# Transformer block: modulated norms, windowed self-attention, top-k cross-attention, gated MLP

A Trainium2 kernel in raw Bass, and a series of changes to it. Each change is traced through the code, then its result is given.

The kernel runs as a chain of `nc.Block`s: modulation from `cond`, keys, queries and values, self-attention, the `w_so` and `w_q` block, cross-attention, and a last block with the output projection and the gated MLP. The shifted input stays in SBUF in `xs`, while heads travel between blocks through DRAM tensors such as `qs_d`, `os_d` and `oc_d`. SP issues the loads and stores, Tensor multiplies and transposes into PSUM, Scalar and Vector empty PSUM, and Pool takes parts of the norms and splits. Most of the order inside a block comes from semaphores that `set_to_one` raises by one, so that `at(count)` asks for `count + 1`. In three blocks SP then raises `s_begun`, for which the other engines wait before their first work.

## The inputs

The reference program's inputs, by name, type and shape:

~~~text
x: float32 [4, 512, 256]
cond_1024: float32 [4, 256]
ctx_1024: float32 [4, 1601, 256]
L0_xcond_w_ada: float32 [256, 2304]
L0_xcond_b_ada: float32 [2304]
L0_xcond_w_qkv: float32 [256, 768]
L0_xcond_b_qkv: float32 [768]
L0_xcond_w_so: float32 [256, 256]
L0_xcond_b_so: float32 [256]
L0_xcond_w_q: float32 [256, 256]
L0_xcond_b_q: float32 [256]
L0_xcond_w_kv: float32 [256, 512]
L0_xcond_b_kv: float32 [512]
L0_xcond_w_co: float32 [256, 256]
L0_xcond_b_co: float32 [256]
L0_xcond_w_m1: float32 [256, 2048]
L0_xcond_b_m1: float32 [2048]
L0_xcond_w_m2: float32 [1024, 256]
L0_xcond_b_m2: float32 [256]
~~~

## The kernel

This version passes the check below. Parts that the changes do not touch are left out, as marked.

~~~python
from contextlib import ExitStack
import concourse.bass as bass
from concourse import mybir
F32 = mybir.dt.float32
BF16 = mybir.dt.bfloat16
ALU = mybir.AluOpType
ACT = mybir.ActivationFunctionType
AX_X = mybir.AxisListType.X
P = 128
HEADS = 16
HD = 16
TOPK = 16
SHIFT = 64
COMBO = 6
PARTS = 3
KROWS = COMBO * HD
BROWS = KROWS + PARTS
LOWEST = -3.4028234663852886e38
BIG = 2.0 ** 100
EPS = 1e-6
def build(nc, x, cond, ctx, w_ada, b_ada, w_qkv, b_qkv, w_so, b_so, w_q, b_q, w_kv, b_kv,
          w_co, b_co, w_m1, b_m1, w_m2, b_m2, out):
    B, L, C = x.shape
    LC = ctx.shape[1]
    HID = w_m2.shape[0]
    KC = C // P
    NT = L // P
    NK = -(-LC // P)
    KLAST = LC - (NK - 1) * P
    U = B * HEADS
    PAIRS = U // 2
    NMOD = w_ada.shape[1] // P
    QSCALE = float(HD) ** -0.5
    HC = HID // P
    with ExitStack() as top:
# ... lines 36 to 39 left out
        def sbuf(stack, name, shape, dt=F32):
            return stack.enter_context(nc.sbuf_tensor(unique(name), shape, dt))
        def psum(stack, name, shape, dt=F32):
            return stack.enter_context(nc.psum_tensor(unique(name), shape, dt))
        fresh = []
        def sem(stack, name):
            fresh.append(stack.enter_context(nc.semaphore(unique(name))))
            return fresh[-1]
        def set_to_one(eng):
            for s in fresh:
                eng.sem_inc(s, 1)
            fresh.clear()
        s_begun = top.enter_context(nc.semaphore("s_begun"))
        def at(count):
            return count + 1
        s_held = top.enter_context(nc.semaphore("s_held"))
        qs_d = nc.dram_tensor("qs_d", [U * HD, COMBO, L], BF16)
        ks_d = nc.dram_tensor("ks_d", [U * HD, COMBO, L], BF16)
        vs_d = nc.dram_tensor("vs_d", [U, P, NT * HD], F32)
        qc_d = nc.dram_tensor("qc_d", [U * HD, COMBO, L], BF16)
        kc_d = nc.dram_tensor("kc_d", [U * HD, COMBO, LC], BF16)
        vc_d = nc.dram_tensor("vc_d", [U, P, NK * HD], F32)
        os_d = nc.dram_tensor("os_d", [2, U * HD, L], F32)
        oc_d = nc.dram_tensor("oc_d", [2, 2, U * HD, L], F32)
# ... lines 64 to 71 left out
        GT = 512 // P
        NG = -(-NK // GT)
# ... lines 74 to 87 left out
        bvs = sbuf(early, "bvs", [1, C])
        bvc = sbuf(early, "bvc", [1, C])
        cs = sbuf(early, "cs", [P, NK, C])
        s_we, s_c = (sem(early, n) for n in ("s_we", "s_c"))
        with ExitStack() as s:
            wa = sbuf(s, "wa", [P, KC, NMOD * P])
            bac = sbuf(s, "bac", [P, NMOD])
            bar = sbuf(s, "bar", [1, NMOD * P])
            condT = sbuf(s, "condT", [P, KC, B])
            sl = sbuf(s, "sl", [P, KC, B])
            slb = sbuf(s, "slb", [P, KC, B, P])
            psM = psum(s, "psM", [P, 512 // B, B])
            psG = [psum(s, f"psG{k}", [P, 512]) for k in range(2)]
            s_x, s_w, s_sl, s_slb = (sem(s, n) for n in ("s_x", "s_w", "s_sl", "s_slb"))
            s_one, s_id, s_m, s_mc, s_g, s_gc = (sem(s, n) for n in
                                                 ("s_one", "s_id", "s_m", "s_mc", "s_g", "s_gc"))
            block = s.enter_context(nc.Block())
            @block.sync
            def _(sp):
                set_to_one(sp)
                for k in range(KC):
                    sp.dma_start(condT[:, k, :], cond[:, k * P:(k + 1) * P].rearrange("b p -> p b"),
                                 allow_slow_non_contiguous=True).then_inc(s_w, 16)
                sp.dma_start(bac[:, :], b_ada.rearrange("(n p) -> p n", p=P),
                             allow_slow_non_contiguous=True).then_inc(s_w, 16)
                sp.dma_start(bar[:, :], b_ada.rearrange("(o n) -> o n", o=1)).then_inc(s_w, 16)
                sp.dma_start(wa[:, :, :], w_ada.rearrange("(k p) n -> p k n", p=P)).then_inc(s_w, 16)
                for b in range(B):
                    sp.dma_start(xs[:, b, 0:NT - 1, :],
                                 x[b, SHIFT:L - SHIFT, :].rearrange("(t p) c -> p t c", p=P)).then_inc(s_x, 16)
                    sp.dma_start(xs[0:SHIFT, b, NT - 1, :], x[b, L - SHIFT:L, :]).then_inc(s_x, 16)
                    sp.dma_start(xs[SHIFT:P, b, NT - 1, :], x[b, 0:SHIFT, :]).then_inc(s_x, 16)
                load_context(sp, 0, cs, s_c)
                sp.dma_start(wkv[:, :, :], w_kv.rearrange("(k p) n -> p k n", p=P)).then_inc(s_we, 16)
                sp.dma_start(bk[:, :], column(b_kv[0:C]), allow_slow_non_contiguous=True).then_inc(s_we, 16)
                sp.dma_start(bvc[:, :], row(b_kv[C:2 * C])).then_inc(s_we, 16)
                sp.dma_start(wqkv[:, :, :], w_qkv.rearrange("(k p) n -> p k n", p=P)).then_inc(s_we, 16)
                sp.dma_start(bqk[:, :], column(b_qkv[0:2 * C]), allow_slow_non_contiguous=True).then_inc(s_we, 16)
                sp.dma_start(bvs[:, :], row(b_qkv[2 * C:3 * C])).then_inc(s_we, 16)
                sp.wait_ge(s_x, at(48 * B))
            @block.gpsimd
            def _(pool):
                nc.gpsimd.memset(ident[:, :], 0.0).then_inc(s_id, 1)
                nc.gpsimd.memset(mhalf[:, :], -0.5)
                pool.wait_ge(s_id, at(1))
                nc.gpsimd.affine_select(out=ident[:, :], in_=ident[:, :], compare_op=ALU.not_equal,
                                        fill=1.0, base=0, pattern=[[-1, P]],
                                        channel_multiplier=1).then_inc(s_id, 1)
                pool.wait_ge(s_id, at(2))
                nc.gpsimd.tensor_copy(identb[:, :], ident[:, :]).then_inc(s_id, 1)
                nc.gpsimd.tensor_scalar(negbig[:, :], ident[:, :], -BIG, None, ALU.mult).then_inc(s_id, 1)
            @block.scalar
            def _(act):
                act.wait_ge(s_w, at(16 * (KC + 3)))
                nc.scalar.activation(sl[:, :, :], condT[:, :, :], ACT.Silu).then_inc(s_sl, 1)
            @block.vector
            def _(dve):
                nc.vector.memset(ones[:, :], 1.0).then_inc(s_one, 1)
                dve.wait_ge(s_sl, at(1))
                dve.wait_ge(s_one, at(1))
                for k in range(KC):
                    for b in range(B):
                        nc.vector.tensor_scalar(slb[:, k, b, :], ones[:, :], sl[:, k, b:b + 1], None,
                                                ALU.mult).then_inc(s_slb, 1)
                dve.wait_ge(s_m, at(1))
                for b in range(B):
                    nc.vector.tensor_tensor(modT[:, :, b], psM[:, 0:NMOD, b], bac[:, :], ALU.add).then_inc(s_mc, 1)
                dve.wait_ge(s_mc, at(B))
                for part in (1, 4, 7):
                    m = modT[:, part * KC:(part + 1) * KC, :]
                    nc.vector.tensor_scalar(m, m, 1.0, None, ALU.add).then_inc(s_mc, 1)
                for n in range(3 * B):
                    dve.wait_ge(s_g, at(n + 1))
                    nc.vector.tensor_copy(gate[:, n // B, n % B, :], psG[n % 2][:, 0:C]).then_inc(s_gc, 1)
            @block.tensor
            def _(pe):
                pe.wait_ge(s_sl, at(1))
                for n in range(NMOD):
                    for k in range(KC):
                        mm = nc.tensor.matmul(psM[:, n, :], wa[:, k, n * P:(n + 1) * P], sl[:, k, :],
                                              start=(k == 0), stop=(k == KC - 1))
                mm.then_inc(s_m, 1)
                pe.wait_ge(s_slb, at(KC * B))
                for n in range(3 * B):
                    g, b = n // B, n % B
                    cols = slice((3 * g + 2) * C, (3 * g + 3) * C)
                    if n >= 2:
                        pe.wait_ge(s_gc, at(n - 1))
                    nc.tensor.matmul(psG[n % 2][:, 0:C], ones[0:1, :], bar[:, cols], start=True, stop=False)
                    for k in range(KC):
                        mm = nc.tensor.matmul(psG[n % 2][:, 0:C], slb[:, k, b, :], wa[:, k, cols],
                                              start=False, stop=(k == KC - 1))
                    mm.then_inc(s_g, 1)
        def norm_buffers(s):
            t = {}
            t["st"] = sbuf(s, "st", [P, NT, 6])
            t["mv"] = sbuf(s, "mv", [P, NT, 2])
            t["ve"] = sbuf(s, "ve", [P, NT])
            t["rs"] = sbuf(s, "rs", [P, NT])
# ... lines 187 to 191 left out
            return t
        def norm_vector(dve, t, b, added=None, n=None):
            for w in range(NT):
                if added is not None:
# ... lines 196 to 204 left out
            for w in range(NT):
                nc.vector.tensor_scalar(t["xn"][:, w, :], xs[:, b, w, :], t["mv"][:, w, 0:1],
                                        t["rs"][:, w:w + 1], ALU.subtract, ALU.mult).then_inc(t["xnorm"], 1)
        def norm_pool(pool, t, b):
            pool.wait_ge(t["aggr"], at(NT * (b + 1)))
            pool.wait_ge(t["xnorm"], at(NT * b))
            pool.sem_inc(s_held, 1)
            nc.gpsimd.tensor_scalar(t["ve"][:, :], t["mv"][:, :, 1], EPS, None, ALU.add).then_inc(t["var"], 1)
            pool.wait_ge(t["var"], at(b + 1))
            nc.gpsimd.tensor_tensor(t["rs"][:, :], t["ve"][:, :], mhalf[:, :], ALU.pow).then_inc(t["rstd"], 1)
        def norm_tensor(pe, t, b):
            pe.wait_ge(t["hready"], at(KC * b))
            for w in range(NT):
                pe.wait_ge(t["xnorm"], at(NT * b + w + 1))
                for k in range(KC):
                    nc.tensor.transpose(t["psX"][k][:, w * P:(w + 1) * P], t["xn"][:, w, k * P:(k + 1) * P],
                                        ident[:, :]).then_inc(t["turned"], 1)
        def norm_scalar(act, t, b, which, used, uses):
            act.wait_ge(t["turned"], at(KC * NT * (b + 1)))
# ... lines 224 to 259 left out
        def split_pool(pool, t, b, J, j, n, up):
            R, Pt = t["R"][j % 2], t["Pt"][j % 2]
            last = PARTS - 1 if up else 0
            pool.wait_ge(t["part2"], at(J * b + j + 1))
            nc.gpsimd.tensor_tensor(Pt[:, last, 0:n], R[:, 0:n], Pt[:, 1, 0:n], ALU.subtract).then_inc(t["part3"], 1)
# ... lines 265 to 285 left out
        def add_vector(dve, t, n, y, b, w, which, first=False):
            dve.wait_ge(t["summed"], at(n + 1))
            if not first:
                dve.wait_ge(t["added"], at(n - 1))
            nc.vector.tensor_tensor(t["tmp"][y][:, :], t["psV"][y][:, 0:C],
                                    gate[:, which, bass.ds(b, 1), :], ALU.mult).then_inc(t["gated"], 1)
            dve.wait_ge(t["gated"], at(n + 1))
            xt = xs[:, b, w, :]
            nc.vector.tensor_tensor(xt, xt, t["tmp"][y][:, :], ALU.add).then_inc(t["added"], 1)
# ... lines 295 to 312 left out
        def head_major(ap):
            return ap.rearrange("p (h d) -> p h d", d=HD)
        with ExitStack() as s:
# ... lines 316 to 326 left out
            JC = KC * NG
            J = JC + 2 * KC
            NV = NK + NT
# ... lines 330 to 342 left out
            def _(sp):
                def body(b, more):
                    if more:
                        sp.wait_ge(s_turned, at(JC * (b + 1)))
                        sp.sem_inc(s_held, 1)
                        load_context(sp, b + 1, cs, s_c)
                    for j in range(JC):
                        split_sync(sp, f, b, J, j, width[j], kc_d, j % KC, (j // KC) * GT * P, False)
                    sp.wait_ge(s_vc, at(NV * b + NK))
                    sp.sem_inc(s_held, 1)
                    sp.dma_start(vc_d[bass.ds(b * HEADS, HEADS), :, :].rearrange("h p n -> p h n"),
                                 vhc[:, :, :, :].rearrange("p h w d -> p h (w d)")).then_inc(s_vcd, 16)
                    for j in range(JC, J):
                        split_sync(sp, f, b, J, j, L, qs_d if isq[j] else ks_d, j % KC, 0, isq[j])
                    sp.wait_ge(s_vc, at(NV * (b + 1)))
                    sp.sem_inc(s_held, 1)
                    sp.dma_start(vs_d[bass.ds(b * HEADS, HEADS), :, :].rearrange("h p n -> p h n"),
                                 vhs[:, :, :, :].rearrange("p h w d -> p h (w d)")).then_inc(s_vsd, 16)
                set_to_one(sp)
                sp.sem_inc(s_begun, 1)
                batches(sp, body)
                for k in range(2):
                    sp.wait_ge(f["parted"][k], at(16 * PARTS * B * J // 2))
                sp.wait_ge(s_vcd, at(16 * B))
                sp.wait_ge(s_vsd, at(16 * B))
            @block.gpsimd
            def _(pool):
                pool.wait_ge(s_begun, 1)
                nc.gpsimd.memset(vhc[KLAST // 32 * 32:P, :, NK - 1, :], 0.0).then_inc(s_z, 1)
                pool.wait_ge(s_z, at(1))
                with pool.Fori(0, B) as b:
                    norm_pool(pool, t, b)
                    for j in range(J):
                        split_pool(pool, f, b, J, j, width[j], isq[j])
            @block.vector
            def _(dve):
                dve.wait_ge(s_begun, 1)
                def copies(b, start):
                    if not start:
                        dve.wait_ge(s_v, at(NV * (b - 1) + NK))
                    for g in range(NG):
                        for k in range(KC):
                            dve.wait_ge(s_turned, at(JC * b + KC * g + k + 1))
                            nc.vector.tensor_copy(cT[:, k, g * GT * P:g * GT * P + gw[g]],
                                                  psX[k][:, 0:gw[g]]).then_inc(s_ct, 1)
                def body(b, more):
                    norm_vector(dve, t, b)
                    for j in range(JC):
                        split_vector(dve, f, b, J, j, width[j], False)
                    if more:
                        copies(b + 1, False)
                    for j in range(JC, J):
                        split_vector(dve, f, b, J, j, L, isq[j])
                dve.wait_ge(s_we, at(96))
                nc.vector.tensor_scalar(bqks[:, 0:KC], bqk[:, 0:KC], QSCALE, None, ALU.mult).then_inc(s_bs, 1)
                nc.vector.tensor_copy(bqks[:, KC:2 * KC], bqk[:, KC:2 * KC]).then_inc(s_bs, 1)
                copies(0, True)
                batches(dve, body)
            @block.scalar
            def _(act):
                act.wait_ge(s_begun, 1)
                act.wait_ge(s_we, at(96))
                act.wait_ge(s_bs, at(2))
                act.wait_ge(s_z, at(1))
                with act.Fori(0, B) as b:
                    for j in range(JC):
                        split_scalar(act, f, b, J, j, width[j], bk[:, j % KC:j % KC + 1], 1.0)
                        if j == 0:
                            act.wait_ge(s_vcd, at(16 * b))
                        for kt in beside(j):
                            act.wait_ge(s_v, at(NV * b + kt + 1))
                            nc.scalar.copy(vhc[0:rows[kt], :, kt, :],
                                           head_major(psV[kt % 2][0:rows[kt], 0:C])).then_inc(s_vc, 1)
                        if j == JC - 3:
                            norm_scalar(act, t, b, 0, s_v, NV)
                    for j in range(JC, J):
                        i = j - JC
                        split_scalar(act, f, b, J, j, L, bqks[:, i:i + 1], QSCALE if isq[j] else 1.0)
                        if j == JC:
                            act.wait_ge(s_vsd, at(16 * b))
                        for m in beside(j):
                            act.wait_ge(s_v, at(NV * b + m + 1))
                            nc.scalar.copy(vhs[:, :, m - NK, :], head_major(psV[m % 2][:, 0:C])).then_inc(s_vc, 1)
            @block.tensor
            def _(pe):
                pe.wait_ge(s_begun, 1)
                def context_transposes(b, start):
                    pe.wait_ge(s_c, at(32 * (b + 1)))
                    if not start:
                        pe.wait_ge(t["hready"], at(KC * b))
                    for g in range(NG):
                        for k in range(KC):
                            pe.wait_ge(s_ct, at(JC * b if g == 0 else JC * b + KC * (g - 1) + k + 1))
                            for kt in range(g * GT, min(NK, (g + 1) * GT)):
                                r = rows[kt]
                                tr = nc.tensor.transpose(psX[k][:, (kt - g * GT) * P:(kt - g * GT) * P + r],
                                                         cs[0:r, kt, k * P:(k + 1) * P], ident[0:r, 0:r])
                            tr.then_inc(s_turned, 1)
                def values(b, m, r, bias, lhs, rhs):
                    pe.wait_ge(s_vc, at(NV * b if m < 2 else NV * b + m - 1))
                    nc.tensor.matmul(psV[m % 2][0:r, 0:C], ones[0:1, 0:r], bias, start=True, stop=False)
                    for k in range(KC):
                        mm = nc.tensor.matmul(psV[m % 2][0:r, 0:C], lhs(k), rhs(k), start=False, stop=(k == KC - 1))
                    mm.then_inc(s_v, 1)
                def body(b, more):
                    for j in range(JC):
# ... lines 449 to 497 left out
        with ExitStack() as s:
            G = 4
            NG = U // G
            LOADS = 3
            NS = 4
            Q = [sbuf(s, f"Q{k}", [P, G * L], BF16) for k in range(NS)]
            K = [sbuf(s, f"K{k}", [P, G * L], BF16) for k in range(NS)]
            V = [sbuf(s, f"V{k}", [P, G, NT * HD]) for k in range(NS)]
            VO = [sbuf(s, f"VO{k}", [P, G * NT, 4 * HD]) for k in range(NS)]
            W = sbuf(s, "W", [P, 2, L])
            OL = [sbuf(s, f"OL{y}", [4 * HD, L]) for y in range(2)]
# ... lines 509 to 529 left out
            def _(sp):
                set_to_one(sp)
                def load(g, k):
                    rows = bass.ds(g * (G * HD), G * HD)
                    for dst, src in ((K[k], ks_d), (Q[k], qs_d)):
                        sp.dma_start(dst[0:KROWS, :].rearrange("r (u l) -> r u l", l=L),
                                     src[rows, :, :].rearrange("(u d) c l -> (d c) u l", d=HD)).then_inc(s_ld[k], 16)
                    sp.dma_start(V[k][:, :, :], vs_d[bass.ds(g * G, G), :, :].rearrange("u p n -> p u n")
                                 ).then_inc(s_ld[k], 16)
                def body(g, k, i, left):
                    for r in range(G // 2):
                        n = g * 2 + r
                        sp.wait_ge(s_ol, at(n + 1))
                        sp.sem_inc(s_held, 1)
                        for z in range(2):
                            sp.dma_start(os_d[z, bass.ds(n * 2 * HD, 2 * HD), :],
                                         OL[r][z * 2 * HD:(z + 1) * 2 * HD, :]).then_inc(s_st[r], 16)
                    if left == NS:
                        load(g + NS, k)
                    if left == NS - 1:
                        for r in range(G // 2):
                            sp.wait_ge(s_st[r], at(32 * (HEADS // G)))
                        divide_sync(sp, o, 0, os_d)
                for k in range(NS):
                    load(k, k)
                groups(sp, body)
                for r in range(G // 2):
                    sp.wait_ge(s_st[r], at(32 * NG))
            @block.gpsimd
            def _(pool):
                def front(g, k, i, left):
                    y = k % 2
                    pool.wait_ge(s_ld[k], at(16 * LOADS * (i + 1)))
                    pool.sem_inc(s_held, 1)
                    for r in range(2):
                        vo = VO[k][:, :, :].rearrange("p (u w) n -> p u w n", w=NT)[:, r:G:2, :, r * HD:(r + 1) * HD]
                        v = V[k][:, r:G:2, :].rearrange("p u (w d) -> p u w d", d=HD)
                        nc.gpsimd.tensor_copy(vo, v).then_inc(s_vo, 1)
                    pool.wait_ge(s_mx, at(G * (g + 1)))
                    parts_of_minus(pool, s_chain, 5 * g, mx[y][:, :], nm[:, :], r1[:, :],
                                   [mp[y][:, :, a] for a in range(PARTS)])
                pool.wait_ge(s_set, at(4 * NS))
                groups(pool, front)
            @block.vector
            def _(dve):
                beside_v = [(VO[k][:, :, :].rearrange("p (u w) n -> p u w n", w=NT)[:, r:G:2, :, :], 2 + r)
                            for k in range(NS) for r in range(2)]
                set_ones(dve, s_set, K, [VO[k][:, :, :] for k in range(NS)],
                         [v[:, :, :, c * HD:(c + 1) * HD] for v, c in beside_v])
                def maxima_into_q(g, k):
                    dve.wait_ge(s_mt, at(g + 1))
                    nc.vector.tensor_copy(Q[k][KROWS:BROWS, :], psT[0:PARTS, :]).then_inc(s_qb, 1)
                def front(g, y):
                    for j in range(G):
                        dve.wait_ge(s_sc, at(G * g + j + 1))
                        nc.vector.tensor_reduce(mx[y][:, j * NT:(j + 1) * NT],
                                                psS[j % 2][:, :].rearrange("p (w k) -> p w k", k=P),
                                                AX_X, ALU.max).then_inc(s_mx, 1)
                def body(g, k, i, left):
                    if left >= 2:
                        front(g + 2, k % 2)
                    if left:
                        maxima_into_q(g + 1, (k + 1) % NS)
                front(0, 0)
                front(1, 1)
                maxima_into_q(0, 0)
                groups(dve, body)
                for k in range(KC):
                    divide_vector(dve, o, 0, k)
            @block.scalar
            def _(act):
                def body(g, k, i, left):
                    for j in range(G):
                        n = g * G + j
                        act.wait_ge(s_pv, at(G * g if j < 2 else n - 1))
                        act.wait_ge(s_b, at(n + 1))
                        nc.scalar.activation(W[:, j % 2, :], psB[j % 2][:, :], ACT.Exp).then_inc(s_e, 1)
                        if j % 2:
                            r = j // 2
                            act.wait_ge(s_pv, at(n + 1))
                            act.wait_ge(s_st[r], at(32 * g))
                            nc.scalar.copy(OL[r][:, :], psO[r][0:4 * HD, :]).then_inc(s_ol, 1)
                groups(act, body)
# ... lines 613 to 668 left out
        def cross_attention():
            NS = 4
            LOADS = 3
            NW = 4
            assert NS * NK % NW == 0
            NCH = 16
            RUN = -(-LC // NCH)
            LCE = LC + LC % 2
            CROWS = KROWS + 1 + PARTS
            OWN = NT - 1
            FT = 5
            RT = 5
            rows = [min(P, LC - kt * P) for kt in range(NK)]
            with ExitStack() as s:
                Q = [sbuf(s, f"Q{k}", [P, L], BF16) for k in range(NS)]
                K = [sbuf(s, f"K{k}", [P, LC], BF16) for k in range(NS)]
                V = [sbuf(s, f"V{k}", [P, NK, HD]) for k in range(NS)]
                VO = [sbuf(s, f"VO{k}", [P, NK, 2 * HD]) for k in range(NS)]
                W = sbuf(s, "W", [P, NW, L])
                OL = [sbuf(s, f"OL{y}", [P, L]) for y in range(2)]
# ... lines 689 to 702 left out
                S = [[sbuf(s, f"S{r}_{w}", [P, LCE]) for w in range(NT)] for r in range(2)]
                M = sbuf(s, "M", [P, LC])
                N = [[sbuf(s, f"N{r}_{w}", [P, LCE], BF16) for w in range(NT)] for r in range(2)]
# ... lines 706 to 736 left out
                    def store(n, y):
                        sp.wait_ge(s_ol, at(n + 1))
                        sp.sem_inc(s_held, 1)
                        for r in range(2):
                            sp.dma_start(oc_d[:, :, bass.ds((2 * n + r) * HD, HD), :],
                                         OL[y][r * 4 * HD:(r + 1) * 4 * HD, :]).then_inc(s_st[y], 16)
# ... lines 743 to 765 left out
                def _(pool):
# ... lines 767 to 776 left out
                    def front(u, k):
# ... lines 778 to 784 left out
                        pool.wait_ge(s_chain, at(8 * u + 1))
                        nc.gpsimd.tensor_tensor(half[:, :], both[:, 0:2], both[:, 2:4], ALU.add).then_inc(s_chain, 1)
                        pool.wait_ge(s_chain, at(8 * u + 2))
                        nc.gpsimd.tensor_tensor(mp[r][:, 0, 0:1], half[:, 0:1], half[:, 1:2], ALU.add
# ... lines 789 to 803 left out
                            pool.sem_inc(s_held, 1)
                            front(NS * i + k + 2, k2)
                    for k in range(NS - 2):
                        values(U - NS + k + 2, k + 2, U // NS - 1)
                        pool.wait_ge(s_b, at(NK * (U - NS + k + 1)))
                        front(U - NS + k + 2, k + 2)
                    add_parts(pool, 0)
                @block.vector
                def _(dve):
                    set_ones(dve, s_set, K, [VO[k][:, :, :] for k in range(NS)],
                             [VO[k][:, :, HD:2 * HD] for k in range(NS)])
                    for k in range(NS):
                        nc.vector.memset(K[k][KROWS:KROWS + 1, :], 0.0).then_inc(s_set, 1)
# ... lines 817 to 831 left out
                    def choice(u, r, w, part):
# ... lines 833 to 847 left out
                        else:
                            dve.wait_ge(s_top, at(FT * n + 3))
                            dve.sem_inc(s_held, 1)
                            nc.vector.tensor_scalar(reach[:, :, :], cands[w][:, :, :], b[:, 7:8], 0.0, ALU.is_ge,
                                                    ALU.add, accum_out=cnt[r][:, w, 0:1]).then_inc(s_top, 1)
                            nc.vector.tensor_scalar(reach8[:, :], cands[w][:, :, 7], b[:, 7:8], 0.0, ALU.is_ge,
                                                    ALU.add, accum_out=cnt[r][:, w, 1:2]).then_inc(s_top, 1)
                            if w == OWN:
                                nc.vector.tensor_scalar(N[r][w][:, :], S[r][w][:, :], b[:, 7:8], None,
# ... lines 857 to 907 left out
                    for w in range(NT):
                        for part in range(NT):
                            runs(0, 0, w, part, True)
                            if w:
                                choice(0, 0, w - 1, part)
                    steps(dve, step)
                    for k in range(KC):
                        divide_vector(dve, o, B, k)
                @block.scalar
                def _(act):
                    def copy_scores(u, r, w):
                        act.wait_ge(s_sc, at(NT * u + w + 1))
                        nc.scalar.copy(S[r][w][:, 0:LC], psS[:, 0:LC]).then_inc(s_ev, 1)
                    def exps(u, k, tiles):
                        for kt in tiles:
# ... lines 923 to 926 left out
                    def rows_into_q(u, k):
                        act.wait_ge(s_mt, at(u + 1))
                        nc.scalar.copy(Q[k][KROWS:CROWS, :], psT[0:1 + PARTS, 0:L]).then_inc(s_qb, 1)
                    def step(u, k, i, left):
                        for w in range(NT):
# ... lines 932 to 939 left out
                        if k % 2:
                            y = k // 2
                            act.wait_ge(s_pv, at(NK * (u + 1)))
                            act.wait_ge(s_st[y], at(32 * i))
                            nc.scalar.copy(OL[y][:, :], psO[:, :]).then_inc(s_ol, 1)
                    act.wait_ge(s_set, at(4 * NS + 2 * NT))
                    for u in range(2):
# ... lines 947 to 1012 left out
        with ExitStack() as s:
            t = norm_buffers(s)
            f = split_buffers(s)
            a = add_buffers(s)
            wso = sbuf(s, "wso", [P, KC, C])
            bso = sbuf(s, "bso", [1, C])
            wq = sbuf(s, "wq", [P, KC, C])
            bq = sbuf(s, "bq", [P, KC])
            bqs = sbuf(s, "bqs", [P, KC])
            s_w, s_bs = (sem(s, n) for n in ("s_w", "s_bs"))
            J = KC
            block = s.enter_context(nc.Block())
            @block.sync
            def _(sp):
                set_to_one(sp)
                sp.sem_inc(s_begun, 1)
                sp.dma_start(wso[:, :, :], w_so.rearrange("(k p) n -> p k n", p=P)).then_inc(s_w, 16)
                sp.dma_start(bso[:, :], row(b_so)).then_inc(s_w, 16)
                sp.dma_start(wq[:, :, :], w_q.rearrange("(k p) n -> p k n", p=P)).then_inc(s_w, 16)
                sp.dma_start(bq[:, :], column(b_q), allow_slow_non_contiguous=True).then_inc(s_w, 16)
                divide_sync(sp, o, 1, os_d)
                with sp.Fori(0, B - 2) as b:
                    divide_sync(sp, o, b + 2, os_d)
                    for j in range(J):
                        split_sync(sp, f, b, J, j, L, qc_d, j, 0, True)
                for b in range(B - 2, B):
                    for j in range(J):
                        split_sync(sp, f, b, J, j, L, qc_d, j, 0, True)
                for k in range(2):
                    sp.wait_ge(f["parted"][k], at(16 * PARTS * B * J // 2))
            @block.gpsimd
            def _(pool):
                pool.wait_ge(s_begun, 2)
                norm_pool(pool, t, 0)
                with pool.Fori(0, B - 1) as b:
                    for j in range(J):
                        split_pool(pool, f, b, J, j, L, True)
                    norm_pool(pool, t, b + 1)
                for j in range(J):
                    split_pool(pool, f, B - 1, J, j, L, True)
            @block.vector
            def _(dve):
                dve.wait_ge(s_begun, 2)
                dve.wait_ge(s_w, at(64))
                nc.vector.tensor_scalar(bqs[:, :], bq[:, :], QSCALE, None, ALU.mult).then_inc(s_bs, 1)
                def residual(b, start):
                    for w in range(NT):
                        add_vector(dve, a, NT * b + w, w % 2, b, w, 0, start and w < 2)
                    norm_vector(dve, t, b, a["added"], NT * b)
                residual(0, True)
                with dve.Fori(0, B - 1) as b:
                    for k in range(KC):
                        divide_vector(dve, o, b + 1, k)
                    for j in range(J):
                        split_vector(dve, f, b, J, j, L, True)
                    residual(b + 1, False)
                for j in range(J):
                    split_vector(dve, f, B - 1, J, j, L, True)
            @block.scalar
            def _(act):
                act.wait_ge(s_begun, 2)
                act.wait_ge(s_bs, at(1))
                norm_scalar(act, t, 0, 1, f["prod"], J)
                with act.Fori(0, B - 1) as b:
                    for j in range(J):
                        split_scalar(act, f, b, J, j, L, bqs[:, j:j + 1], QSCALE)
                    norm_scalar(act, t, b + 1, 1, f["prod"], J)
                for j in range(J):
                    split_scalar(act, f, B - 1, J, j, L, bqs[:, j:j + 1], QSCALE)
            @block.tensor
            def _(pe):
                pe.wait_ge(s_begun, 2)
                pe.wait_ge(s_w, at(64))
                def output(b, start):
                    pe.wait_ge(o["divided"], at(b + 1))
                    for w in range(NT):
                        add_tensor(pe, a, NT * b + w, w % 2, bso[:, :], lambda k: o["oT"][:, k, w * P:(w + 1) * P],
                                   lambda k: wso[:, k, :], KC, start and w < 2)
                def queries(b):
                    pe.wait_ge(t["hready"], at(KC * (b + 1)))
                    for j in range(J):
                        split_tensor(pe, f, b, J, j, L, lambda k: wq[:, k, j * P:(j + 1) * P],
                                     lambda k: t["hT"][:, k, :])
                output(0, True)
                norm_tensor(pe, t, 0)
                with pe.Fori(0, B - 1) as b:
                    queries(b)
                    output(b + 1, False)
                    norm_tensor(pe, t, b + 1)
                queries(B - 1)
# ... lines 1103 to 1110 left out
        s_odd = sem(top, "s_odd")
        def fetch_both(sp, b):
            sp.wait_ge(o["divided"], at(B + b))
            sp.sem_inc(s_held, 1)
            for z in range(2):
                for a, dst in enumerate(((o["oU"], o["oL"])[z], odd[z])):
                    sp.dma_start(dst[:, :, :], oc_d[a, z, bass.ds(b * C, C), :]
                                 .rearrange("(k p) l -> p k l", p=P)).then_inc(s_odd, 16)
        def add_parts(pool, b):
            pool.wait_ge(s_odd, at(16 * 4 * (b + 1)))
            pool.sem_inc(s_held, 1)
            for even, z in ((o["oU"], 0), (o["oL"], 1)):
                nc.gpsimd.tensor_tensor(even[:, :, :], even[:, :, :], odd[z][:, :, :], ALU.add
                                        ).then_inc(o["fetched"], 16)
        cross_attention()
        with ExitStack() as s:
            t = norm_buffers(s)
            a = add_buffers(s)
            SA = [sbuf(s, f"SA{k}", [P, L]) for k in range(2)]
# ... lines 1130 to 1133 left out
            H = HC // 2
            J = 2 * NT
            block = s.enter_context(nc.Block())
            @block.sync
            def _(sp):
                set_to_one(sp)
                sp.sem_inc(s_begun, 1)
                def store(b, n):
                    sp.wait_ge(a["added"], at(n))
                    sp.sem_inc(s_held, 1)
                    ob = out[bass.ds(b, 1), :, :].rearrange("o l c -> (o l) c")
                    sp.dma_start(ob[SHIFT:L - SHIFT, :].rearrange("(t p) c -> p t c", p=P),
                                 xs[:, bass.ds(b, 1), 0:NT - 1, :].rearrange("p o t c -> p (o t) c")).then_inc(s_out, 16)
                    sp.dma_start(ob[L - SHIFT:L, :],
                                 xs[0:SHIFT, bass.ds(b, 1), NT - 1, :].rearrange("p o c -> p (o c)")).then_inc(s_out, 16)
                    sp.dma_start(ob[0:SHIFT, :],
                                 xs[SHIFT:P, bass.ds(b, 1), NT - 1, :].rearrange("p o c -> p (o c)")).then_inc(s_out, 16)
                fetch_both(sp, 1)
                with sp.Fori(0, B - 2) as b:
                    fetch_both(sp, b + 2)
                    store(b, J * (b + 1) + NT)
                store(B - 2, J * (B - 1) + NT)
                store(B - 1, J * B)
                sp.wait_ge(s_out, at(48 * B))
            @block.gpsimd
            def _(pool):
                pool.wait_ge(s_begun, 3)
                norm_pool(pool, t, 0)
                with pool.Fori(1, B) as b:
                    add_parts(pool, b)
                    norm_pool(pool, t, b)
            @block.vector
            def _(dve):
                dve.wait_ge(s_begun, 3)
                def residual(b, n, start):
                    for w in range(NT):
                        add_vector(dve, a, n + w, w % 2, b, w, 1, start and w < 2)
                    norm_vector(dve, t, b, a["added"], n)
                def glu(b, j):
                    n = HC * b + j
                    dve.wait_ge(s_sa, at(n + 1))
                    nc.vector.scalar_tensor_tensor(out=uT[:, j, :], in0=psU[j % 2][:, :],
                                                   scalar=bm1[:, HC + j:HC + j + 1], in1=SA[j % 2][:, :],
                                                   op0=ALU.add, op1=ALU.mult).then_inc(s_gl, 1)
                def body(b, more):
                    for j in range(H):
                        if more and j < KC:
                            divide_vector(dve, o, B + b + 1, j)
                        glu(b, j)
                    n = J * b + NT
                    if more:
                        residual(b + 1, n, False)
                        n = n + NT
                    for j in range(H, HC):
                        glu(b, j)
                    for w in range(NT):
                        add_vector(dve, a, n + w, w % 2, b, w, 2)
                dve.wait_ge(s_wl, at(96))
                residual(0, 0, True)
                with dve.Fori(0, B - 1) as b:
                    body(b, True)
                body(B - 1, False)
            @block.scalar
            def _(act):
                act.wait_ge(s_begun, 3)
                def gates(b):
                    for j in range(HC):
                        n = HC * b + j
                        act.wait_ge(s_u, at(n + 1))
                        act.wait_ge(s_gl, at(HC * b if j < 2 else n - 1))
                        nc.scalar.activation(SA[j % 2][:, :], psA[j % 2][:, :], ACT.Silu, bias=bm1[:, j:j + 1]
                                             ).then_inc(s_sa, 1)
                act.wait_ge(s_wl, at(96))
                norm_scalar(act, t, 0, 2, s_u, HC)
                with act.Fori(0, B - 1) as b:
                    gates(b)
                    norm_scalar(act, t, b + 1, 2, s_u, HC)
                gates(B - 1)
            @block.tensor
            def _(pe):
                pe.wait_ge(s_begun, 3)
                def output(b, n, start):
                    pe.wait_ge(o["divided"], at(B + b + 1))
                    for w in range(NT):
                        add_tensor(pe, a, n + w, w % 2, bco[:, :], lambda k: o["oT"][:, k, w * P:(w + 1) * P],
                                   lambda k: wco[:, k, :], KC, start and w < 2)
                def up(b, j):
                    pe.wait_ge(s_gl, at(HC * b if j < 2 else HC * b + j - 1))
                    for ps, c in ((psA, j * P), (psU, HID + j * P)):
                        for k in range(KC):
                            mm = nc.tensor.matmul(ps[j % 2][:, :], wm1[:, k, c:c + P], t["hT"][:, k, :],
                                                  start=(k == 0), stop=(k == KC - 1))
                    mm.then_inc(s_u, 1)
                def body(b, more):
                    pe.wait_ge(t["hready"], at(KC * (b + 1)))
# ... lines 1229 to 1248 left out
_INS = ['x', 'cond_1024', 'ctx_1024', 'L0_xcond_w_ada', 'L0_xcond_b_ada', 'L0_xcond_w_qkv', 'L0_xcond_b_qkv',
        'L0_xcond_w_so', 'L0_xcond_b_so', 'L0_xcond_w_q', 'L0_xcond_b_q', 'L0_xcond_w_kv', 'L0_xcond_b_kv',
        'L0_xcond_w_co', 'L0_xcond_b_co', 'L0_xcond_w_m1', 'L0_xcond_b_m1', 'L0_xcond_w_m2', 'L0_xcond_b_m2']
def kernel(**inputs):
# ... lines 1253 to 1258 left out
    for name in _INS:
        a = _np.ascontiguousarray(inputs[name])
        arrays[f"in_{name}_dram"] = a
        args.append(nc.dram_tensor(f"in_{name}_dram", a.shape, _mybir.dt.from_np(a.dtype), kind="ExternalInput").ap())
    shape = inputs['x'].shape
    args.append(nc.dram_tensor("out_0_dram", shape, _mybir.dt.from_np(_np.dtype("float32")), kind="ExternalOutput").ap())
# ... lines 1265 to 1268 left out
~~~

## The check

Each version is built for the chip and then run in the instruction-level simulator with its race detector on. The run must end, and the outputs must be finite and agree with the reference within bounds. A version can fail by a data race (a PSUM bank conflict among them), a semaphore race, a deadlock, NaN or inf, wrong values, a read of memory that it has not written, or a refusal by the build. The simulator fills memory that was never written with NaN and refuses most reads of bytes that still belong to an earlier tile.

## Change 1, to the kernel above

~~~diff
--- before.py
+++ after.py
@@ -1148,23 +1148,32 @@
                                  xs[0:SHIFT, bass.ds(b, 1), NT - 1, :].rearrange("p o c -> p (o c)")).then_inc(s_out, 16)
                     sp.dma_start(ob[0:SHIFT, :],
                                  xs[SHIFT:P, bass.ds(b, 1), NT - 1, :].rearrange("p o c -> p (o c)")).then_inc(s_out, 16)
-                fetch_both(sp, 1)
+                def fetch(b):
+                    sp.wait_ge(o["divided"], at(b))
+                    sp.sem_inc(s_held, 1)
+                    for z in range(2):
+                        for a, dst in enumerate(((o["oU"], o["oL"])[z], odd[z])):
+                            sp.dma_start(dst[:, :, :], oc_d[a, z, bass.ds(b * C, C), :]
+                                         .rearrange("(k p) l -> p k l", p=P)).then_inc(s_odd, 16)
+                for b in range(2):
+                    fetch(b)
                 with sp.Fori(0, B - 2) as b:
-                    fetch_both(sp, b + 2)
+                    fetch(b + 2)
                     store(b, J * (b + 1) + NT)
                 store(B - 2, J * (B - 1) + NT)
                 store(B - 1, J * B)
                 sp.wait_ge(s_out, at(48 * B))
             @block.gpsimd
             def _(pool):
-                pool.wait_ge(s_begun, 3)
-                norm_pool(pool, t, 0)
-                with pool.Fori(1, B) as b:
-                    add_parts(pool, b)
+                with pool.Fori(0, B) as b:
+                    pool.wait_ge(s_odd, at(16 * 4 * (b + 1)))
+                    pool.sem_inc(s_held, 1)
+                    for even, z in ((o["oU"], 0), (o["oL"], 1)):
+                        nc.gpsimd.tensor_tensor(even[:, :, :], even[:, :, :], odd[z][:, :, :], ALU.add
+                                                ).then_inc(o["fetched"], 16)
                     norm_pool(pool, t, b)
             @block.vector
             def _(dve):
-                dve.wait_ge(s_begun, 3)
                 def residual(b, n, start):
                     for w in range(NT):
                         add_vector(dve, a, n + w, w % 2, b, w, 1, start and w < 2)
~~~

The change gives the last block its own fetch and addition for every batch from 0, with fetch waiting on o["divided"] at(b), and drops the s_begun waits of Pool and Vector there. Two things are to be checked: whether batch 0 is fetched, added and divided once across cross_attention and this block, and whether fetch's wait keeps o["oU"], o["oL"] and odd until their last readers finish.

`cross_attention` keeps `add_parts(pool, 0)`, which waits for `s_odd` at(16 * 4), that is 65, and it keeps the division with index B. `s_odd` belongs to `top` and only grows. Pool's new loop starts at b = 0 and asks `s_odd` for 65 again, a count that Pool has already seen. The wait passes at once on the earlier fetch, and batch 0 is added a second time.

`fetch` asks `o["divided"]` for at(b): 1 for batch 0 and 2 for batch 1. The self-attention output alone gives this semaphore B divisions, which is why `fetch_both` counts from at(B + b). Both waits pass at once, and neither concerns Pool's addition in this block.

So Pool's first `tensor_tensor` rewrites `o["oU"]` in place while `fetch(0)` has SP's DMA write the same tile. No semaphore leads from that addition to the DMA, and two unordered writes of `oU` are a data race. The surplus 64 on `s_odd` also lets each later addition pass one fetch early, a second fault that needs later trips of the loop.

Verdict: it fails with a data race.

Result: the version failed with a data race.

~~~text
RaceCondition: Single-core race (core 0)
WRITE(oU) without proper synchronization with prior op WRITE(oU) which is Pool instruction #968, but this WRITE is only synchronized with Pool instructions through #967. The current op is SDMA packets on HWDGE queue of SP (qSPDynamicHW) engines 0,1,2,3,4,5,6,7,8,9,10,11,12,13,14,15 (#597 on engine 0).
Prior Instruction I-8952 :  PL TensorTensor out=[dt.float32@oU_set:[[1024, 128], [1, 1024]]] in=[dt.float32@oU_set:[[1024, 128], [1, 1024]], dt.float32@odd0_set:[[1024, 128], [1, 1024]]] op=AluOpType.add  update:S[s_fetched]+=16
[cut]
~~~

## Change 2, to the kernel above

~~~diff
--- before.py
+++ after.py
@@ -1052,7 +1052,6 @@
                     split_pool(pool, f, B - 1, J, j, L, True)
             @block.vector
             def _(dve):
-                dve.wait_ge(s_begun, 2)
                 dve.wait_ge(s_w, at(64))
                 nc.vector.tensor_scalar(bqs[:, :], bq[:, :], QSCALE, None, ALU.mult).then_inc(s_bs, 1)
                 def residual(b, start):
@@ -1070,7 +1069,6 @@
                     split_vector(dve, f, B - 1, J, j, L, True)
             @block.scalar
             def _(act):
-                act.wait_ge(s_begun, 2)
                 act.wait_ge(s_bs, at(1))
                 norm_scalar(act, t, 0, 1, f["prod"], J)
                 with act.Fori(0, B - 1) as b:
~~~

The change removes the s_begun waits with which the Vector and Scalar engines open the block that applies w_so and w_q. Two things are to be checked: whether dve.wait_ge(s_w, at(64)) passes only after set_to_one and all four weight loads, and whether act.wait_ge(s_bs, at(1)) and the waits in norm_scalar hold the Scalar engine until bqs and its other inputs are written.

Behind `set_to_one(sp)` and `sp.sem_inc(s_begun, 1)`, SP issues four loads on `s_w`: `wso`, `bso`, `wq` and `bq`, 16 each. With the 1 from `set_to_one` that makes 65, and `at(64)` is 65. The Trainium skill (DMA: Bandwidth & Descriptors) states that only a DMA's full 16 means that all its data has landed, and here every count is needed. Vector therefore passes after all four loads. They are issued behind `set_to_one` and the increment of `s_begun`, so the removed wait is implied and every fresh semaphore has its 1.

`s_bs` gets 1 from `set_to_one` and 1 from Vector's `tensor_scalar` into `bqs`. `act.wait_ge(s_bs, at(1))` asks for 2, so Scalar needs both, and Vector's count lies behind `s_w`. `norm_scalar` then asks `t["turned"]` for KC * NT counts above the one. `norm_tensor` gives one per transpose, KC * NT per batch, on Tensor, which keeps `pe.wait_ge(s_begun, 2)`. Scalar's inputs are thus written before it reads them.

Verdict: it passes the check.

Result: the version passed the check.

## Change 3, to the kernel above

This one passes the check and is taken as given; a later change starts from it.

~~~diff
--- before.py
+++ after.py
@@ -376,7 +376,6 @@
                         split_pool(pool, f, b, J, j, width[j], isq[j])
             @block.vector
             def _(dve):
-                dve.wait_ge(s_begun, 1)
                 def copies(b, start):
                     if not start:
                         dve.wait_ge(s_v, at(NV * (b - 1) + NK))
@@ -400,7 +399,6 @@
                 batches(dve, body)
             @block.scalar
             def _(act):
-                act.wait_ge(s_begun, 1)
                 act.wait_ge(s_we, at(96))
                 act.wait_ge(s_bs, at(2))
                 act.wait_ge(s_z, at(1))
@@ -425,7 +423,6 @@
                             nc.scalar.copy(vhs[:, :, m - NK, :], head_major(psV[m % 2][:, 0:C])).then_inc(s_vc, 1)
             @block.tensor
             def _(pe):
-                pe.wait_ge(s_begun, 1)
                 def context_transposes(b, start):
                     pe.wait_ge(s_c, at(32 * (b + 1)))
                     if not start:
~~~

## Change 4, to the kernel above

~~~diff
--- before.py
+++ after.py
@@ -91,14 +91,18 @@
         s_we, s_c = (sem(early, n) for n in ("s_we", "s_c"))
         with ExitStack() as s:
             wa = sbuf(s, "wa", [P, KC, NMOD * P])
-            bac = sbuf(s, "bac", [P, NMOD])
             bar = sbuf(s, "bar", [1, NMOD * P])
             condT = sbuf(s, "condT", [P, KC, B])
             sl = sbuf(s, "sl", [P, KC, B])
-            slb = sbuf(s, "slb", [P, KC, B, P])
+            rows = sbuf(s, "rows", [B, NMOD * P])
+            sel = sbuf(s, "sel", [B, B, P])
+            NR = -(-NMOD * P // 512)
+            wide = [min(512, NMOD * P - n * 512) for n in range(NR)]
+            columns = [n for n in range(NMOD) if n // KC % 3 != 2]
+            psR = [psum(s, f"psR{k}", [B, 512]) for k in range(2)]
             psM = psum(s, "psM", [P, 512 // B, B])
             psG = [psum(s, f"psG{k}", [P, 512]) for k in range(2)]
-            s_x, s_w, s_sl, s_slb = (sem(s, n) for n in ("s_x", "s_w", "s_sl", "s_slb"))
+            s_x, s_w, s_sl, s_sel, s_r, s_rc = (sem(s, n) for n in ("s_x", "s_w", "s_sl", "s_sel", "s_r", "s_rc"))
             s_one, s_id, s_m, s_mc, s_g, s_gc = (sem(s, n) for n in
                                                  ("s_one", "s_id", "s_m", "s_mc", "s_g", "s_gc"))
             block = s.enter_context(nc.Block())
@@ -108,8 +112,6 @@
                 for k in range(KC):
                     sp.dma_start(condT[:, k, :], cond[:, k * P:(k + 1) * P].rearrange("b p -> p b"),
                                  allow_slow_non_contiguous=True).then_inc(s_w, 16)
-                sp.dma_start(bac[:, :], b_ada.rearrange("(n p) -> p n", p=P),
-                             allow_slow_non_contiguous=True).then_inc(s_w, 16)
                 sp.dma_start(bar[:, :], b_ada.rearrange("(o n) -> o n", o=1)).then_inc(s_w, 16)
                 sp.dma_start(wa[:, :, :], w_ada.rearrange("(k p) n -> p k n", p=P)).then_inc(s_w, 16)
                 for b in range(B):
@@ -138,21 +140,24 @@
                 nc.gpsimd.tensor_scalar(negbig[:, :], ident[:, :], -BIG, None, ALU.mult).then_inc(s_id, 1)
             @block.scalar
             def _(act):
-                act.wait_ge(s_w, at(16 * (KC + 3)))
+                act.wait_ge(s_w, at(16 * (KC + 2)))
                 nc.scalar.activation(sl[:, :, :], condT[:, :, :], ACT.Silu).then_inc(s_sl, 1)
+                for n in range(NR):
+                    act.wait_ge(s_r, at(n + 1))
+                    nc.scalar.copy(rows[:, n * 512:n * 512 + wide[n]], psR[n % 2][:, 0:wide[n]]).then_inc(s_rc, 1)
             @block.vector
             def _(dve):
                 nc.vector.memset(ones[:, :], 1.0).then_inc(s_one, 1)
-                dve.wait_ge(s_sl, at(1))
                 dve.wait_ge(s_one, at(1))
-                for k in range(KC):
-                    for b in range(B):
-                        nc.vector.tensor_scalar(slb[:, k, b, :], ones[:, :], sl[:, k, b:b + 1], None,
-                                                ALU.mult).then_inc(s_slb, 1)
+                dve.wait_ge(s_id, at(2))
+                for b in range(B):
+                    nc.vector.tensor_scalar(sel[:, b, :], ones[0:B, :], ident[0:B, b:b + 1], None, ALU.mult
+                                            ).then_inc(s_sel, 1)
                 dve.wait_ge(s_m, at(1))
-                for b in range(B):
-                    nc.vector.tensor_tensor(modT[:, :, b], psM[:, 0:NMOD, b], bac[:, :], ALU.add).then_inc(s_mc, 1)
-                dve.wait_ge(s_mc, at(B))
+                for g in range(3):
+                    nc.vector.tensor_copy(modT[:, 3 * g * KC:(3 * g + 2) * KC, :],
+                                          psM[:, 3 * g * KC:(3 * g + 2) * KC, :]).then_inc(s_mc, 1)
+                dve.wait_ge(s_mc, at(3))
                 for part in (1, 4, 7):
                     m = modT[:, part * KC:(part + 1) * KC, :]
                     nc.vector.tensor_scalar(m, m, 1.0, None, ALU.add).then_inc(s_mc, 1)
@@ -162,22 +167,28 @@
             @block.tensor
             def _(pe):
                 pe.wait_ge(s_sl, at(1))
-                for n in range(NMOD):
+                pe.wait_ge(s_one, at(1))
+                for n in range(NR):
+                    if n >= 2:
+                        pe.wait_ge(s_rc, at(n - 1))
+                    ps, cols = psR[n % 2][:, 0:wide[n]], slice(n * 512, n * 512 + wide[n])
+                    nc.tensor.matmul(ps, ones[0:1, 0:B], bar[:, cols], start=True, stop=False)
                     for k in range(KC):
-                        mm = nc.tensor.matmul(psM[:, n, :], wa[:, k, n * P:(n + 1) * P], sl[:, k, :],
-                                              start=(k == 0), stop=(k == KC - 1))
-                mm.then_inc(s_m, 1)
-                pe.wait_ge(s_slb, at(KC * B))
+                        mm = nc.tensor.matmul(ps, sl[:, k, :], wa[:, k, cols], start=False, stop=(k == KC - 1))
+                    mm.then_inc(s_r, 1)
+                pe.wait_ge(s_rc, at(NR))
+                pe.wait_ge(s_id, at(2))
+                for n in columns:
+                    tr = nc.tensor.transpose(psM[:, n, :], rows[:, n * P:(n + 1) * P], ident[0:B, 0:B])
+                tr.then_inc(s_m, 1)
+                pe.wait_ge(s_sel, at(B))
                 for n in range(3 * B):
                     g, b = n // B, n % B
                     cols = slice((3 * g + 2) * C, (3 * g + 3) * C)
                     if n >= 2:
                         pe.wait_ge(s_gc, at(n - 1))
-                    nc.tensor.matmul(psG[n % 2][:, 0:C], ones[0:1, :], bar[:, cols], start=True, stop=False)
-                    for k in range(KC):
-                        mm = nc.tensor.matmul(psG[n % 2][:, 0:C], slb[:, k, b, :], wa[:, k, cols],
-                                              start=False, stop=(k == KC - 1))
-                    mm.then_inc(s_g, 1)
+                    nc.tensor.matmul(psG[n % 2][:, 0:C], sel[:, b, :], rows[:, cols], start=True, stop=True
+                                     ).then_inc(s_g, 1)
         def norm_buffers(s):
             t = {}
             t["st"] = sbuf(s, "st", [P, NT, 6])
~~~

The change computes the modulation as rows through psR, transposes the columns listed in columns into psM, and forms the gates by multiplying rows with sel. Two things are to be checked: whether modT's copies and all later readers touch only columns that the transposes have written, and whether s_r, s_rc, s_id and s_sel order every use of psR, rows, ident and sel after its write.

`columns` keeps each n whose part `n // KC` is not 2, 5 or 8. Vector's copies take `psM[:, 3 * g * KC:(3 * g + 2) * KC, :]`, parts 3g and 3g + 1, the same columns. The added 1.0 goes to parts 1, 4 and 7, all copied, and `add_vector` takes its factor from `gate`, filled from `psG`. `s_m` is raised on the last transpose alone; the Trainium skill (TensorE: Matmul & The Clock Gate) states that matmuls complete in program order, so it covers them all.

Scalar's wait on `s_w` matches KC + 2 loads issued behind `set_to_one`, so work behind `s_sl` finds every semaphore at its one. Tensor refills `psR[n % 2]` at n - 1 counts of `s_rc`, after copy n - 2. Scalar reads it at n + 1 counts of `s_r`, and the transposes wait for all NR copies into `rows`. Pool passes `s_id` at(1) only with the memset and `set_to_one`, so at(2) means that `affine_select` has finished. Vector and Tensor both wait for it, and B counts of `s_sel` cover `sel`.

Verdict: it passes the check.

Result: the version passed the check.

## Change 5, on top of change 3

~~~diff
--- before.py
+++ after.py
@@ -367,7 +367,6 @@
                 sp.wait_ge(s_vsd, at(16 * B))
             @block.gpsimd
             def _(pool):
-                pool.wait_ge(s_begun, 1)
                 nc.gpsimd.memset(vhc[KLAST // 32 * 32:P, :, NK - 1, :], 0.0).then_inc(s_z, 1)
                 pool.wait_ge(s_z, at(1))
                 with pool.Fori(0, B) as b:
@@ -423,6 +422,7 @@
                             nc.scalar.copy(vhs[:, :, m - NK, :], head_major(psV[m % 2][:, 0:C])).then_inc(s_vc, 1)
             @block.tensor
             def _(pe):
+                pe.wait_ge(s_begun, 1)
                 def context_transposes(b, start):
                     pe.wait_ge(s_c, at(32 * (b + 1)))
                     if not start:
~~~

The change removes Pool's s_begun wait before the memset of vhc and puts the Tensor engine's s_begun wait back in the same block. Two things are to be checked: whether both waits on s_z at(1) pass only after the memset has completed, in whichever order set_to_one runs, and whether the bytes that vhc takes have no access outstanding from the earlier block at that time.

The memset of `vhc` adds 1 to `s_z` on completion, and `set_to_one` adds 1; `at(1)` is 2. Pool's wait and Scalar's wait each need both counts, in either order, so neither passes before the memset is done. Pool then meets `norm_pool`, which asks `t["aggr"]` for NT counts above the one. Vector reaches `norm_vector` behind `copies(0, True)`, which needs Tensor's counts on `s_turned`, and Tensor again stands behind `s_begun`, after all of `set_to_one`.

For the bytes of `vhc`, the removed wait reported that SP had come past `sp.wait_ge(s_x, at(48 * B))`, the loads of `xs`, a buffer that stays in use. The loads into `condT`, `bac`, `bar` and `wa` make 16 * (KC + 3) on `s_w`, and Scalar waited for all of them before its `Silu`. The remaining accesses are engine work of the earlier `nc.Block`. The version with the removed wait passes, and whatever keeps the bytes apart likely does not depend on that wait and remains.

Verdict: it passes the check.

Result: the version passed the check.

## Change 6, on top of change 2

~~~diff
--- before.py
+++ after.py
@@ -1058,6 +1058,8 @@
                     for w in range(NT):
                         add_vector(dve, a, NT * b + w, w % 2, b, w, 0, start and w < 2)
                     norm_vector(dve, t, b, a["added"], NT * b)
+                for k in range(KC):
+                    divide_vector(dve, o, 0, k)
                 residual(0, True)
                 with dve.Fori(0, B - 1) as b:
                     for k in range(KC):
@@ -1079,7 +1081,6 @@
                     split_scalar(act, f, B - 1, J, j, L, bqs[:, j:j + 1], QSCALE)
             @block.tensor
             def _(pe):
-                pe.wait_ge(s_begun, 2)
                 pe.wait_ge(s_w, at(64))
                 def output(b, start):
                     pe.wait_ge(o["divided"], at(b + 1))
~~~

The change adds divide_vector calls for batch 0 before residual(0, True) in the block that applies w_so, and removes the Tensor engine's s_begun wait there. Two things are to be checked: whether batch 0 is divided once, so that o["divided"] keeps the counts that divide_sync and output expect, and whether pe.wait_ge(s_w, at(64)) holds the first matmuls until set_to_one and the loads are done.

The self-attention block has SP run `divide_sync(sp, o, 0, os_d)` and Vector end with `divide_vector(dve, o, 0, k)` for every k, so batch 0 is already divided. The added loop makes the same calls again. Semaphores of `o` only grow, so every threshold that index 0 asks for has been met, and the repeated calls wait for nothing new.

SP meanwhile goes from its four weight loads to `divide_sync(sp, o, 1, os_d)`, which brings batch 1 into the same buffers. In the version it starts from, the first division of this block has index 1 and needs that load, so the load waits for no division here. Vector, past `s_w`, reads `o["oL"]` for batch 0 while the DMA for batch 1 writes it: a data race. The repeated division also puts `o["divided"]` ahead of `output`'s at(b + 1), but only after that read.

Tensor's place holds: `at(64)` is 65, four loads of 16 and the 1 from `set_to_one`, behind which SP issues the loads.

Verdict: it fails with a data race.

Result: the version failed with a data race.

~~~text
RaceCondition: Single-core race (core 0)
READ(oL) without proper synchronization with prior op WRITE(oL) that updates s_fetched to 65, but this READ only waited on s_fetched >= 33. The prior op is SDMA packets on HWDGE queue of SP (qSPDynamicHW) engines 0,1,2,3,4,5,6,7,8,9,10,11,12,13,14,15 (#302 on engine 0).
Prior Instruction I-3521 :  SP DMACopy out=[dt.float32@oL_set:[[1024, 128], [512, 2], [1, 512]]] in=[dt.float32@os_d_set+655360:[[512, 128], [65536, 2], [1, 512]]] queue=qSPDynamicHW mode=Copy oob_is_err=True cce_op=AluOpType.bypass single_packet=False ant_dge_precooked=True  update:S[s_fetched]+=16
Current Instruction I-3667 : DVE Reciprocal wait:S[s_fetched]>=33 out=[dt.float32@oR_set:[[1024, 128], [1, 512]]] in=[dt.float32@oL_set:[[1024, 128], [1, 512]]]  update:S[s_inverted]++1
~~~
